# A change to a kernel

A Trainium2 kernel in raw Bass for eight cores. Each change is traced through the code before it is run; then its result is given, and at the end why.

## The inputs

From the reference program:

~~~python
kernel_name = 'mk_seq_preln_d1_jaxref_2048_480d27'
~~~

The reference program's inputs, by name, type and shape, before any split over the cores:

~~~text
L0_attn_u: float32 [1, 8192, 2048]
L0_attn_A_factors: float32 [8, 2, 2]
L0_attn_W_b_rank: float32 [2048, 64]
L0_attn_W_b_state: float32 [64, 256]
L0_attn_W_c_rank: float32 [256, 64]
L0_attn_W_c_model: float32 [64, 2048]
L0_attn_D_vec: float32 [2048]
L0_ffn_gate_w: int32 [8192, 2048]
L0_ffn_gate_scale: float32 [8192]
L0_ffn_up_w: int32 [8192, 2048]
L0_ffn_up_scale: float32 [8192]
L0_ffn_down_w: int32 [2048, 8192]
L0_ffn_down_scale: float32 [2048]
~~~

## The kernel

This version passes the check below.

~~~python
import numpy as np
import concourse.bass as bass
import concourse.mybir as mybir
from concourse.bass_utils import run_bass_kernel_spmd
from contextlib import ExitStack
F32 = mybir.dt.float32
BF16 = mybir.dt.bfloat16
F16 = mybir.dt.float16
U8 = mybir.dt.uint8
AF = mybir.ActivationFunctionType
ALU = mybir.AluOpType
NCORE = 8
T = 1024
H = 512
KC = 16
D = 2048
NG = 4
NP = 8
UG = 3 * NP
NU = NG * UG
WB = NP * 128
NX = 8
NR = 4
NW = 3
EPS = 1e-5
def build_nc():
    nc = bass.Bass("TRN2", target_bir_lowering=False)
    u_in = nc.dram_tensor("u_in", [D, T], F32, kind="ExternalInput")
    w_d = nc.dram_tensor("w_d", [NU, 128, 4 * WB], U8, kind="ExternalInput")
    wbr_d = nc.dram_tensor("wbr_d", [128, KC * 64], F32, kind="ExternalInput")
    wbs_d = nc.dram_tensor("wbs_d", [64, 256], F32, kind="ExternalInput")
    wcr_d = nc.dram_tensor("wcr_d", [128, 128], F32, kind="ExternalInput")
    wcm_d = nc.dram_tensor("wcm_d", [64, D], F32, kind="ExternalInput")
    dv_d = nc.dram_tensor("dv_d", [128, KC], F32, kind="ExternalInput")
    dvr_d = nc.dram_tensor("dvr_d", [1, D], F32, kind="ExternalInput")
    af_d = nc.dram_tensor("af_d", [1, 32], F32, kind="ExternalInput")
    gsc_d = nc.dram_tensor("gsc_d", [128, 64], F32, kind="ExternalInput")
    usc_d = nc.dram_tensor("usc_d", [128, 64], F32, kind="ExternalInput")
    dsc_d = nc.dram_tensor("dsc_d", [128, KC], F32, kind="ExternalInput")
    out_d = nc.dram_tensor("out_d", [D, T], F32, kind="ExternalOutput")
    ctx = ExitStack()
    sb = lambda name, shape, dt: ctx.enter_context(nc.sbuf_tensor(name, shape, dt))
    sem = lambda name: ctx.enter_context(nc.semaphore(name))
    with nc.sbuf_tensor("xln", [128, KC * T], BF16) as xln:
        pass
    xh = sb("xh", [128, KC * T], F16)
    early = ExitStack()
    sbe = lambda name, shape, dt: early.enter_context(nc.sbuf_tensor(name, shape, dt))
    xsq = sbe("xsq", [128, 4 * T], BF16)
    diag = sbe("diag", [128, 2 * D], BF16)
    var_sb = sbe("var_sb", [128, T], F32)
    t3w = sbe("t3w", [65, D], BF16)
    early.close()
    xt = sb("xt", [128, 3 * NP * H], F16)
    w0 = sb("w0", [128, 7 * WB], F16)
    w1 = sb("w1", [128, 7 * WB], F16)
    early = ExitStack()
    with nc.sbuf_tensor("wbr_f", [128, KC * 64], F32) as wbr_f:
        pass
    tmp_sb = sbe("tmp_sb", [128, 2 * T], BF16)
    wbr_c = sbe("wbr_c", [128, KC * 128], BF16)
    t3x = sbe("t3x", [65, T], BF16)
    t1_sb = sbe("t1_sb", [64, T], BF16)
    mub = sbe("mub", [128, T], BF16)
    early.close()
    w2 = sb("w2", [128, 7 * WB], F16)
    w_sb = (w0, w1, w2)
    with nc.sbuf_tensor("x_sb", [128, KC * T], F32) as x_sb:
        pass
    hb = sb("hb", [128, 7 * NP * H], BF16)
    sg_sb = sb("sg_sb", [128, 4 * H], F32)
    early = ExitStack()
    q0_sb = sbe("q0_sb", [64, 256], F32)
    q1_sb = sbe("q1_sb", [64, 256], F32)
    qt_sb = sbe("qt_sb", [128, 128], F32)
    wcr_sb = sbe("wcr_sb", [128, 128], F32)
    onesf = sbe("onesf", [128, 128], F32)
    ident = sbe("ident", [128, 128], F32)
    early.close()
    ts0 = sb("ts0", [128, 4 * H], F32)
    ts1 = sb("ts1", [128, 4 * H], F32)
    ts_sb = (ts0, ts1)
    raw_sb = [sb(f"raw{i}", [128, 4 * WB], U8) for i in range(NR)]
    gs_sb = sb("gs_sb", [128, 64], F32)
    us_sb = sb("us_sb", [128, 64], F32)
    ds_sb = sb("ds_sb", [128, KC], F32)
    rb = sb("rb", [128, T], BF16)
    af_sb = sb("af_sb", [64, 32], F32)
    g_sb = sb("g_sb", [64, 64], BF16)
    dv_sb = sb("dv_sb", [128, KC], F32)
    dvh_sb = sb("dvh_sb", [128, KC], BF16)
    dvl_sb = sb("dvl_sb", [128, KC], F32)
    onesb = sb("onesb", [128, 128], BF16)
    eps_sb = sb("eps_sb", [128, 1], F32)
    n128 = sb("n128", [128, 1], F32)
    bank = [ctx.enter_context(nc.psum_tensor(f"bank{i}", [128, T], F32)) for i in range(4)]
    MU, SQ, Y0, Y1 = bank
    Y = (Y0, Y1)
    small = Y1
    PB = ((bank[0][:, 0:H], bank[0][:, H:T], bank[1][:, 0:H], bank[1][:, H:T]),
          (bank[2][:, 0:H], bank[2][:, H:T], bank[3][:, 0:H], bank[3][:, H:T]))
    x_in = [sem(f"x_in{q}") for q in range(NX)]
    af_in = sem("af_in")
    wbr_in = sem("wbr_in")
    att_in = sem("att_in")
    t3w_in = sem("t3w_in")
    scl_in = sem("scl_in")
    raw_in = [sem(f"raw_in{i}") for i in range(NR)]
    ident_set = sem("ident_set")
    ones_set = sem("ones_set")
    bfly = sem("bfly")
    wmean_mm = sem("wmean_mm")
    wbr_cent = sem("wbr_cent")
    qt_mm = sem("qt_mm")
    qt_cp = sem("qt_cp")
    g_mm = sem("g_mm")
    g_cp = sem("g_cp")
    dvs_done = sem("dvs_done")
    diag_done = sem("diag_done")
    x_cast = sem("x_cast")
    x_sq = sem("x_sq")
    ln1_mm = sem("ln1_mm")
    t1_mm = sem("t1_mm")
    t1_cp = sem("t1_cp")
    t3_mm = sem("t3_mm")
    mu_sq = sem("mu_sq")
    var_done = sem("var_done")
    ln_done = sem("ln_done")
    r_done = sem("r_done")
    t3_done = sem("t3_done")
    xr_done = sem("xr_done")
    y_mm = sem("y_mm")
    x1_done = sem("x1_done")
    x1_bf = sem("x1_bf")
    x1_sq = sem("x1_sq")
    ln2_mm = sem("ln2_mm")
    mu_neg = sem("mu_neg")
    xm_done = sem("xm_done")
    xln_done = sem("xln_done")
    x1_st = sem("x1_st")
    xt_done = sem("xt_done")
    conv0 = sem("conv0")
    conv = sem("conv")
    s_done = sem("s_done")
    std_half = sem("std_half")
    std_gate = sem("std_gate")
    std_up = sem("std_up")
    std_silu = sem("std_silu")
    p1_mm = sem("p1_mm")
    p6_mm = sem("p6_mm")
    p7_mm = sem("p7_mm")
    p5_mm = sem("p5_mm")
    p2_mm = sem("p2_mm")
    p4_mm = sem("p4_mm")
    p3_mm = sem("p3_mm")
    p1_cp = sem("p1_cp")
    u2_done = sem("u2_done")
    u3_done = sem("u3_done")
    c22_done = sem("c22_done")
    c21_done = sem("c21_done")
    c12_done = sem("c12_done")
    c11_rd = sem("c11_rd")
    silu_done = sem("silu_done")
    h_done = sem("h_done")
    t_done = sem("t_done")
    ds_done = sem("ds_done")
    out_st = [sem("out_st0"), sem("out_st1")]
    u_v = u_in[:, :].rearrange("(k p) s -> p k s", p=128)
    out_v = out_d[:, :].rearrange("(k p) s -> p k s", p=128)
    x_v = x_sb[:, :].rearrange("p (k s) -> p k s", s=T)
    def xk(k, lo=0, hi=T):
        return x_sb[:, k * T + lo:k * T + hi]
    def xlnk(k, lo=0, hi=T):
        return xln[:, k * T + lo:k * T + hi]
    def xhk(k):
        return xh[:, k * T:(k + 1) * T]
    def half(hh):
        return hh * H, (hh + 1) * H
    def unit(n):
        gr, i = divmod(n + 2, UG)
        if i < 2 * NP:
            return gr, i % 2, i // 2
        return gr, 2, i - 2 * NP
    def c11_count(n):
        gr, what, j = unit(n)
        return 2 * NP * gr + (NP if what == 2 else 0) + j
    def pair_tiles(gr, j):
        return 2 * NP * gr + j, 2 * NP * gr + NP + j
    A11, A12, A22, S3, S1, S2, S4 = range(7)
    def wblk(n, b):
        return w_sb[(n + 2) % NW][:, b * WB:(b + 1) * WB]
    def wk(n, b, k):
        return w_sb[(n + 2) % NW][:, b * WB + k * 128:b * WB + (k + 1) * 128]
    B11, T3, B21, B22, T1, T2, T4 = range(7)
    def hk(b, j):
        return hb[:, (b * NP + j) * H:(b * NP + j + 1) * H]
    def xk16(b, k):
        if b < T1:
            o = ((b // 2) * NP + k) * T + (b % 2) * H
            return xh[:, o:o + H]
        o = ((b - T1) * NP + k) * H
        return xt[:, o:o + H]
    def xall(b):
        if b < T1:
            v = xh[:, (b // 2) * NP * T:(b // 2 + 1) * NP * T]
            v = v.rearrange("p (k s) -> p k s", s=T)
            return v[:, :, (b % 2) * H:(b % 2 + 1) * H]
        v = xt[:, (b - T1) * NP * H:(b - T1 + 1) * NP * H]
        return v.rearrange("p (k s) -> p k s", s=H)
    C11, U2, P1, U3 = range(4)
    def ts(n, i):
        return ts_sb[n % 2][:, i * H:(i + 1) * H]
    def sg(i):
        return sg_sb[:, i * H:(i + 1) * H]
    with nc.Block() as blk:
        @blk.sync
        def _(y):
            per = KC // NX
            for q in range(NX):
                y.dma_start(x_v[:, per * q:per * (q + 1), :],
                            u_v[:, per * q:per * (q + 1), :]).then_inc(x_in[q], 16)
                if q == 3:
                    for u in range(2):
                        y.dma_start(raw_sb[u][:, :], w_d[u, :, :]).then_inc(raw_in[u], 16)
            for u in range(2, NR):
                y.dma_start(raw_sb[u][:, :], w_d[u, :, :]).then_inc(raw_in[u], 16)
            for c in range(KC):
                y.wait_ge(x1_done, c + 1)
                y.dma_start(out_v[:, c, :], xk(c)).then_inc(x1_st, 16)
            for u in range(NR, NU):
                if u < NR + 2:
                    y.wait_ge(conv0, 4 * (u - NR + 1))
                else:
                    y.wait_ge(conv, 2 * (u - NR - 1))
                y.dma_start(raw_sb[u % NR][:, :], w_d[u, :, :]).then_inc(raw_in[u % NR], 16)
        @blk.gpsimd
        def _(g):
            g.dma_start(t3w[0:64, :], wcm_d[:, :]).then_inc(t3w_in, 16)
            g.dma_start(t3w[64:65, :], dvr_d[:, :]).then_inc(t3w_in, 16)
            g.dma_start(gs_sb[:, :], gsc_d[:, :]).then_inc(scl_in, 16)
            g.dma_start(us_sb[:, :], usc_d[:, :]).then_inc(scl_in, 16)
            g.dma_start(ds_sb[:, :], dsc_d[:, :]).then_inc(scl_in, 16)
            g.wait_ge(ones_set, 1)
            g.affine_select(ident[:, :], onesf[:, :], pattern=[[1, 128]], base=0,
                            channel_multiplier=-1, compare_op=ALU.is_equal,
                            fill=0.0).then_inc(ident_set, 1)
            g.wait_ge(x1_st, 16 * KC)
            for gr in range(NG):
                for c in range(NP):
                    n = UG * gr + 2 * NP + c - 2
                    if gr > 0:
                        g.wait_ge(out_st[c % 2], 32 * ((gr - 1) * 4 + c // 2 + 1))
                    g.wait_ge(c11_rd, c11_count(n))
                    g.wait_ge(ds_done, 3 * (gr * NP + c + 1))
                    g.dma_start(out_v[:, c, :], ts_sb[n % 2][:, 0:2 * H],
                                accum_op=ALU.add).then_inc(out_st[c % 2], 16)
                    g.dma_start(out_v[:, NP + c, :], ts_sb[n % 2][:, 2 * H:4 * H],
                                accum_op=ALU.add).then_inc(out_st[c % 2], 16)
            for i in range(2):
                g.wait_ge(out_st[i], 32 * NG * NP // 2)
        @blk.tensor
        def _(t):
            t.wait_ge(wbr_in, 16)
            t.wait_ge(ones_set, 3)
            for k in range(KC):
                mm = t.matmul(small[:, 0:64], onesf[:, :], wbr_f[:, k * 64:(k + 1) * 64],
                              start=(k == 0), stop=(k == KC - 1))
            mm.then_inc(wmean_mm, 1)
            for k in range(KC):
                st, sp = (k == 0), (k == KC - 1)
                sq = (k % 4) * T
                t.wait_ge(x_cast, k + 1)
                if k == 0:
                    t.wait_ge(wbr_cent, 1)
                if k == 8:
                    t.wait_ge(ident_set, 1)
                    t.wait_ge(bfly, 16)
                    t.matmul(small[:, H:H + 64], q0_sb[:, 0:128], ident[0:64, 0:64],
                             start=True, stop=True)
                    t.matmul(small[:, H + 64:H + 128], q0_sb[:, 128:256], ident[0:64, 0:64],
                             start=True, stop=True).then_inc(qt_mm, 1)
                if k == 11:
                    t.wait_ge(att_in, 32)
                    t.wait_ge(qt_cp, 1)
                    t.matmul(small[0:64, 0:64], qt_sb[:, 0:64], wcr_sb[:, 0:64],
                             start=True, stop=False)
                    t.matmul(small[0:64, 0:64], qt_sb[:, 64:128], wcr_sb[:, 64:128],
                             start=False, stop=True).then_inc(g_mm, 1)
                for hh in range(2):
                    lo, hi = half(hh)
                    t.matmul(MU[:, lo:hi], onesb[:, :], xlnk(k, lo, hi), start=st, stop=sp)
                for hh in range(2):
                    lo, hi = half(hh)
                    mm = t.matmul(Y0[:, lo:hi], wbr_c[:, k * 128:(k + 1) * 128],
                                  xlnk(k, lo, hi), start=st, stop=sp)
                mm.then_inc(t1_mm, 1)
                t.wait_ge(x_sq, k + 1)
                for hh in range(2):
                    lo, hi = half(hh)
                    mm = t.matmul(SQ[:, lo:hi], onesb[:, :], xsq[:, sq + lo:sq + hi],
                                  start=st, stop=sp)
                mm.then_inc(ln1_mm, 1)
            t.wait_ge(g_cp, 1)
            for hh in range(2):
                lo, hi = half(hh)
                t.wait_ge(t1_cp, hh + 1)
                t.matmul(Y1[0:64, lo:hi], g_sb[:, :], t1_sb[:, lo:hi],
                         start=True, stop=True).then_inc(t3_mm, 1)
            t.wait_ge(diag_done, 32)
            t.wait_ge(t3w_in, 32)
            t.wait_ge(t3_done, 4)
            def sums2(k):
                st, sp = (k == 0), (k == KC - 1)
                sq = (k % 4) * T
                t.wait_ge(x1_bf, k + 1)
                for hh in range(2):
                    lo, hi = half(hh)
                    t.matmul(MU[:, lo:hi], onesb[:, :], xlnk(k, lo, hi), start=st, stop=sp)
                t.wait_ge(x1_sq, k + 1)
                for hh in range(2):
                    lo, hi = half(hh)
                    mm = t.matmul(SQ[:, lo:hi], onesb[:, :], xsq[:, sq + lo:sq + hi],
                                  start=st, stop=sp)
                mm.then_inc(ln2_mm, 1)
            for c in range(KC):
                t.wait_ge(xr_done, c + 1)
                if c >= 2:
                    t.wait_ge(x1_done, c - 1)
                cs = slice(c * 128, (c + 1) * 128)
                for hh in range(2):
                    lo, hi = half(hh)
                    t.matmul(Y[c % 2][:, lo:hi], t3w[:, cs], t3x[:, lo:hi],
                             start=True, stop=False)
                    t.matmul(Y[c % 2][:, lo:hi], diag[:, cs], xlnk(c, lo, hi),
                             start=False, stop=False)
                    mm = t.matmul(Y[c % 2][:, lo:hi], diag[:, D + c * 128:D + (c + 1) * 128],
                                  xlnk(c, lo, hi), start=False, stop=True)
                mm.then_inc(y_mm, 1)
                if c >= 2:
                    sums2(c - 2)
            sums2(KC - 2)
            sums2(KC - 1)
            t.wait_ge(conv0, 8)
            for k in range(KC):
                t.wait_ge(xln_done, k + 1)
                for i in range(4):
                    lo, hi = half(i % 2)
                    b = (A11, A12, S3, A22)[2 * (i // 2) + k // NP]
                    mm = t.matmul(PB[0][i], wk(-2, b, k % NP), xh[:, k * T + lo:k * T + hi],
                                  start=(k == 0), stop=(k == KC - 1))
                    if k == KC - 1:
                        mm.then_inc(std_gate, 1)
                    mm = t.matmul(PB[1][i], wk(-1, b, k % NP), xh[:, k * T + lo:k * T + hi],
                                  start=(k == 0), stop=(k == KC - 1))
                    if k == KC - 1:
                        mm.then_inc(std_up, 1)
                if k == NP - 1:
                    mm.then_inc(std_half, 1)
            for n in range(NU - 2):
                gr, what, j = unit(n)
                BA, BB, BC, BD = PB[n % 2]
                mv = hk if what == 2 else xk16
                fresh = what == 2 and j == 0
                t.wait_ge(conv, 2 * (n + 1))
                if n >= 2:
                    pgr, pwhat, pj = unit(n - 2)
                    if pwhat == 1:
                        t.wait_ge(h_done, 4 * (NP * pgr + pj) + 2)
                    else:
                        t.wait_ge(c11_rd, c11_count(n - 2))
                elif n == 0:
                    t.wait_ge(std_silu, 4)
                else:
                    t.wait_ge(h_done, 4)
                if fresh:
                    t.wait_ge(h_done, 4 * (NP * (gr + 1) - 1))
                for k in range(NP):
                    if fresh and k == NP - 1:
                        t.wait_ge(h_done, 4 * (NP * (gr + 1) - 1) + 2)
                    mm = t.matmul(BA, wk(n, A11, k), mv(B11, k), start=(k == 0), stop=(k == NP - 1))
                mm.then_inc(p1_mm, 1)
                t.wait_ge(s_done, 4 * n + 3)
                if n >= 2:
                    t.wait_ge(u2_done, n - 1)
                elif n == 0:
                    t.wait_ge(xt_done, 3)
                if fresh:
                    t.wait_ge(t_done, 4 * (NP * (gr + 1) - 1))
                for k in range(NP):
                    if fresh and k == NP - 1:
                        t.wait_ge(t_done, 4 * (NP * (gr + 1) - 1) + 3)
                    mm = t.matmul(BB, wk(n, S2, k), mv(T2, k), start=(k == 0), stop=(k == NP - 1))
                mm.then_inc(p6_mm, 1)
                if n >= 2:
                    t.wait_ge(c21_done, n - 1)
                for k in range(NP):
                    mm = t.matmul(BD, wk(n, S3, k), mv(T3, k), start=(k == 0), stop=(k == NP - 1))
                mm.then_inc(p7_mm, 1)
                if n >= 2:
                    t.wait_ge(c12_done, n - 1)
                for k in range(NP):
                    mm = t.matmul(BC, wk(n, S1, k), mv(T1, k), start=(k == 0), stop=(k == NP - 1))
                mm.then_inc(p5_mm, 1)
                t.wait_ge(p1_cp, n + 1)
                for k in range(NP):
                    mm = t.matmul(BA, wk(n, A12, k), mv(B21, k), start=False, stop=(k == NP - 1),
                                  skip_group_check=True)
                mm.then_inc(p2_mm, 1)
                t.wait_ge(u3_done, n + 1)
                if fresh:
                    t.wait_ge(t_done, 4 * NP * (gr + 1))
                elif n == 0:
                    t.wait_ge(xt_done, 4)
                for k in range(NP):
                    mm = t.matmul(BD, wk(n, A22, k), mv(T4, k), start=False, stop=(k == NP - 1),
                                  skip_group_check=True)
                mm.then_inc(p4_mm, 1)
                t.wait_ge(c22_done, n + 1)
                t.wait_ge(s_done, 4 * n + 4)
                for k in range(NP):
                    mm = t.matmul(BC, wk(n, S4, k), mv(B22, k), start=False, stop=(k == NP - 1),
                                  skip_group_check=True)
                mm.then_inc(p3_mm, 1)
        @blk.scalar
        def _(s):
            s.dma_start(af_sb[:, :], af_d[0:1, :].to_broadcast([64, 32])).then_inc(af_in, 16)
            s.dma_start(q0_sb[:, :], wbs_d[:, :]).then_inc(af_in, 16)
            s.dma_start(wbr_f[:, :], wbr_d[:, :]).then_inc(wbr_in, 16)
            s.dma_start(wcr_sb[:, :], wcr_d[:, :]).then_inc(att_in, 16)
            s.dma_start(dv_sb[:, :], dv_d[:, :]).then_inc(att_in, 16)
            s.wait_ge(ones_set, 3)
            for k in range(KC):
                s.wait_ge(x_in[k * NX // KC], 16)
                if k >= 4:
                    s.wait_ge(ln1_mm, k - 3)
                s.activation(xsq[:, (k % 4) * T:(k % 4 + 1) * T], xk(k),
                             AF.Square).then_inc(x_sq, 1)
                if 7 <= k < 15:
                    u, b = divmod(k - 7, 4)
                    s.wait_ge(raw_in[u], 16)
                    s.activation(wblk(u - 2, b), raw_sb[u][:, b * WB:(b + 1) * WB], AF.Identity,
                                 bias=n128[:, :]).then_inc(conv0, 1)
            def rstd(n, sums):
                s.wait_ge(sums, KC)
                for hh in range(2):
                    lo, hi = half(hh)
                    if n == 1:
                        s.wait_ge(r_done, 2)
                    s.activation(var_sb[:, lo:hi], MU[:, lo:hi],
                                 AF.Square).then_inc(mu_sq, 1)
                for hh in range(2):
                    lo, hi = half(hh)
                    s.wait_ge(var_done, 2 * n + hh + 1)
                    s.activation(var_sb[:, lo:hi], var_sb[:, lo:hi], AF.Ln,
                                 bias=eps_sb[:, :]).then_inc(ln_done, 1)
                for hh in range(2):
                    lo, hi = half(hh)
                    s.wait_ge(ln_done, 2 * n + hh + 1)
                    s.activation(rb[:, lo:hi], var_sb[:, lo:hi], AF.Exp,
                                 scale=-0.5).then_inc(r_done, 1)
            rstd(0, ln1_mm)
            for c in range(KC):
                s.wait_ge(x1_done, c + 1)
                s.copy(xlnk(c), xk(c)).then_inc(x1_bf, 1)
                if c >= 4:
                    s.wait_ge(ln2_mm, c - 3)
                s.activation(xsq[:, (c % 4) * T:(c % 4 + 1) * T], xk(c),
                             AF.Square).then_inc(x1_sq, 1)
            rstd(1, ln2_mm)
            s.wait_ge(scl_in, 48)
            s.wait_ge(xln_done, KC)
            s.wait_ge(x1_st, 16 * KC)
            def convert(n, b):
                if b == 0:
                    s.wait_ge(raw_in[(n + 2) % NR], 16 * ((n + 2) // NR + 1))
                    if n >= NW:
                        s.wait_ge(p3_mm, n - NW + 1)
                    elif n == 1:
                        s.wait_ge(std_gate, 4)
                    elif n == 2:
                        s.wait_ge(std_up, 4)
                s.activation(w_sb[(n + 2) % NW][:, b * WB:(b + 2) * WB],
                             raw_sb[(n + 2) % NR][:, b * WB:(b + 2) * WB], AF.Identity,
                             bias=n128[:, :]).then_inc(conv, 1)
            convert(0, 0)
            convert(0, 2)
            for i in range(4):
                m = pair_tiles(0, 0)[i // 2]
                s.wait_ge(std_gate, i + 1)
                s.activation(sg(i), PB[0][i], AF.Silu,
                             scale=gs_sb[:, m:m + 1]).then_inc(std_silu, 1)
            convert(1, 0)
            convert(1, 2)
            for n in range(NU - 2):
                gr, what, j = unit(n)
                BA = PB[n % 2][0]
                s.wait_ge(p1_mm, n + 1)
                if n >= 2:
                    s.wait_ge(c12_done, n - 1)
                    pgr, pwhat, pj = unit(n - 2)
                    if pwhat == 1:
                        s.wait_ge(h_done, 4 * (NP * pgr + pj + 1))
                    if pwhat == 2:
                        s.wait_ge(out_st[n % 2], 32 * (4 * pgr + pj // 2 + 1))
                s.copy(ts(n, P1), BA).then_inc(p1_cp, 1)
                if n + 2 < NU - 2:
                    convert(n + 2, 0)
                    convert(n + 2, 2)
                if what == 1:
                    continue
                if what == 0:
                    m, m2 = pair_tiles(gr, j)
                    fn, sc1, sc2 = AF.Silu, gs_sb[:, m:m + 1], gs_sb[:, m2:m2 + 1]
                    o11, o12, o21, o22 = sg(0), sg(1), sg(2), sg(3)
                    made = silu_done
                    s.wait_ge(h_done, 4 * (NP * gr + j))
                else:
                    fn, sc1, sc2 = AF.Identity, ds_sb[:, j:j + 1], ds_sb[:, NP + j:NP + j + 1]
                    o11, o12, o21, o22 = ts(n, C11), ts(n, U2), ts(n, P1), ts(n, U3)
                    made = ds_done
                s.wait_ge(c22_done, n + 1)
                s.activation(o22, o22, fn, scale=sc2).then_inc(made, 1)
                s.wait_ge(p2_mm, n + 1)
                s.activation(o11, BA, fn, scale=sc1).then_inc(c11_rd, 1)
                s.wait_ge(c21_done, n + 1)
                s.activation(o21, o21, fn, scale=sc2).then_inc(made, 1)
                s.wait_ge(c12_done, n + 1)
                s.activation(o12, o12, fn, scale=sc1).then_inc(made, 1)
        @blk.vector
        def _(v):
            v.memset(onesf[:, :], 1.0).then_inc(ones_set, 1)
            v.memset(onesb[:, :], 1.0 / D)
            v.memset(eps_sb[:, :], EPS)
            v.memset(n128[:, :], -128.0)
            v.memset(wbr_c[:, :].rearrange("p (k r) -> p k r", r=128)[:, :, 64:128], 0.0)
            v.drain().then_inc(ones_set, 2)
            qs = (q0_sb, q1_sb)
            def butterfly(lvl):
                a, b = 1 << lvl, 128 >> lvl
                src = qs[lvl % 2][:, :].rearrange("p (a i b) -> p a i b", a=a, i=2, b=b)
                dst = qs[(lvl + 1) % 2][:, :].rearrange("p (a i b) -> p a i b", a=a, i=2, b=b)
                if lvl > 0:
                    v.wait_ge(bfly, 2 * lvl)
                for j in range(2):
                    col = lvl * 4 + j
                    v.tensor_scalar_mul(dst[:, :, j, :], src[:, :, 0, :], af_sb[:, col:col + 1])
                v.drain()
                for j in range(2):
                    col = lvl * 4 + 2 + j
                    v.scalar_tensor_tensor(dst[:, :, j, :], src[:, :, 1, :],
                                           af_sb[:, col:col + 1], dst[:, :, j, :],
                                           ALU.mult, ALU.add).then_inc(bfly, 1)
            for k in range(KC):
                v.wait_ge(x_in[k * NX // KC], 16)
                v.tensor_copy(xlnk(k), xk(k)).then_inc(x_cast, 1)
                if k in (0, 2, 4, 6):
                    v.wait_ge(af_in, 32)
                    butterfly(k)
                    butterfly(k + 1)
                if k == 1:
                    v.wait_ge(wmean_mm, 1)
                    v.scalar_tensor_tensor(
                        wbr_c[:, :].rearrange("p (k r) -> p k r", r=128)[:, :, 0:64],
                        small[:, 0:64].unsqueeze(1).to_broadcast([128, KC, 64]), -1.0 / D,
                        wbr_f[:, :].rearrange("p (k r) -> p k r", r=64),
                        ALU.mult, ALU.add).then_inc(wbr_cent, 1)
                if k == 9:
                    v.wait_ge(qt_mm, 1)
                    v.tensor_copy(qt_sb[:, :], small[:, H:H + 128]).then_inc(qt_cp, 1)
                if k == 5:
                    v.wait_ge(att_in, 32)
                    v.tensor_copy(dvh_sb[:, :], dv_sb[:, :]).then_inc(dvs_done, 1)
                if k == 7:
                    v.wait_ge(dvs_done, 1)
                    v.tensor_sub(dvl_sb[:, :], dv_sb[:, :], dvh_sb[:, :]).then_inc(dvs_done, 1)
                if k == 12:
                    v.wait_ge(g_mm, 1)
                    v.tensor_copy(g_sb[:, :], small[0:64, 0:64]).then_inc(g_cp, 1)
                if k >= 8:
                    v.wait_ge(ident_set, 1)
                    v.wait_ge(dvs_done, 2)
                    for c in (2 * (k - 8), 2 * (k - 8) + 1):
                        v.tensor_scalar_mul(diag[:, c * 128:(c + 1) * 128], ident[:, :],
                                            dv_sb[:, c:c + 1]).then_inc(diag_done, 1)
                        v.tensor_scalar_mul(diag[:, D + c * 128:D + (c + 1) * 128], ident[:, :],
                                            dvl_sb[:, c:c + 1]).then_inc(diag_done, 1)
            v.wait_ge(t1_mm, KC)
            for hh in range(2):
                lo, hi = half(hh)
                v.tensor_copy(t1_sb[:, lo:hi], Y0[0:64, lo:hi]).then_inc(t1_cp, 1)
            for hh in range(2):
                lo, hi = half(hh)
                v.wait_ge(mu_sq, hh + 1)
                v.tensor_sub(var_sb[:, lo:hi], SQ[:, lo:hi], var_sb[:, lo:hi]).then_inc(var_done, 1)
            for hh in range(2):
                lo, hi = half(hh)
                v.wait_ge(r_done, hh + 1)
                v.wait_ge(t3_mm, hh + 1)
                v.tensor_mul(t3x[0:64, lo:hi], Y1[0:64, lo:hi], rb[0:64, lo:hi]).then_inc(t3_done, 1)
                v.scalar_tensor_tensor(t3x[64:65, lo:hi], MU[64:65, lo:hi], -1.0,
                                       rb[64:65, lo:hi], ALU.mult, ALU.mult).then_inc(t3_done, 1)
            for c in range(KC + 1):
                if c < KC:
                    v.tensor_mul(xlnk(c), xlnk(c), rb[:, :]).then_inc(xr_done, 1)
                if c >= 1:
                    v.wait_ge(y_mm, c)
                    v.tensor_add(xk(c - 1), xk(c - 1), Y[(c - 1) % 2][:, :]).then_inc(x1_done, 1)
            v.wait_ge(ln2_mm, KC)
            for hh in range(2):
                lo, hi = half(hh)
                v.wait_ge(mu_sq, 2 + hh + 1)
                v.tensor_sub(var_sb[:, lo:hi], SQ[:, lo:hi], var_sb[:, lo:hi]).then_inc(var_done, 1)
            v.tensor_scalar_mul(mub[:, :], MU[:, :], -1.0).then_inc(mu_neg, 1)
            v.wait_ge(mu_neg, 1)
            for k in range(KC + 1):
                if k < KC:
                    if k >= 2:
                        v.wait_ge(xln_done, k - 1)
                    v.tensor_add(tmp_sb[:, (k % 2) * T:(k % 2 + 1) * T], xlnk(k),
                                 mub[:, :]).then_inc(xm_done, 1)
                if k >= 1:
                    v.wait_ge(xm_done, k)
                    v.wait_ge(r_done, 4)
                    v.tensor_mul(xhk(k - 1), tmp_sb[:, ((k - 1) % 2) * T:((k - 1) % 2 + 1) * T],
                                 rb[:, :]).then_inc(xln_done, 1)
            def x_sum(o, a, op, b):
                v.tensor_tensor(xall(o), xall(a), xall(b), op).then_inc(xt_done, 1)
            def w_s1(n):
                v.wait_ge(conv, 2 * (n + 1))
                v.tensor_add(wblk(n, S1), wblk(n, S3), wblk(n, A22)).then_inc(s_done, 1)
            def w_s3(n):
                v.tensor_sub(wblk(n, S3), wblk(n, A11), wblk(n, S3)).then_inc(s_done, 1)
            def w_s2(n):
                v.wait_ge(s_done, 4 * n + 1)
                v.tensor_sub(wblk(n, S2), wblk(n, S1), wblk(n, A11)).then_inc(s_done, 1)
            def w_s4(n):
                v.wait_ge(s_done, 4 * n + 3)
                v.tensor_sub(wblk(n, S4), wblk(n, A12), wblk(n, S2)).then_inc(s_done, 1)
            def h_tile(o, j, src, m, i):
                v.scalar_tensor_tensor(hk(o, j), src, us_sb[:, m:m + 1], sg(i),
                                       ALU.mult, ALU.mult).then_inc(h_done, 1)
            def h_sums(gr, j):
                n0 = NP * gr + j
                v.wait_ge(h_done, 4 * (n0 + 1))
                v.tensor_sub(hk(T1, j), hk(T3, j), hk(B11, j)).then_inc(t_done, 1)
                v.tensor_sub(hk(T3, j), hk(B22, j), hk(T3, j)).then_inc(t_done, 1)
                v.wait_ge(t_done, 4 * n0 + 1)
                v.tensor_sub(hk(T2, j), hk(B22, j), hk(T1, j)).then_inc(t_done, 1)
                v.wait_ge(t_done, 4 * n0 + 3)
                v.tensor_sub(hk(T4, j), hk(B21, j), hk(T2, j)).then_inc(t_done, 1)
            v.wait_ge(xln_done, KC)
            x_sum(T1, T3, ALU.subtract, B11)
            v.wait_ge(std_half, 1)
            x_sum(T3, B22, ALU.subtract, T3)
            w_s1(0)
            w_s3(0)
            v.wait_ge(xt_done, 1)
            x_sum(T2, B22, ALU.subtract, T1)
            w_s2(0)
            w_s4(0)
            v.wait_ge(xt_done, 3)
            x_sum(T4, B21, ALU.subtract, T2)
            v.wait_ge(scl_in, 48)
            v.wait_ge(x1_st, 16 * KC)
            for i, o in ((3, B22), (0, B11), (2, B21), (1, T3)):
                v.wait_ge(std_up, i + 1)
                v.wait_ge(std_silu, i + 1)
                h_tile(o, 0, PB[1][i], pair_tiles(0, 0)[i // 2], i)
            h_sums(0, 0)
            for n in range(NU - 2):
                gr, what, j = unit(n)
                BA, BB, BC, BD = PB[n % 2]
                last = n == NU - 3
                m, m2 = pair_tiles(gr, j)
                o22, o21, o12 = ((sg(3), sg(2), sg(1)) if what == 0 else
                                 (ts(n, U3), ts(n, P1), ts(n, U2)))
                hb_n = NP * gr + j
                v.wait_ge(p6_mm, n + 1)
                v.wait_ge(p1_cp, n + 1)
                v.tensor_add(ts(n, U2), BB, ts(n, P1)).then_inc(u2_done, 1)
                if what != 1 and not last:
                    w_s1(n + 1)
                elif what == 1:
                    w_s3(n + 1)
                v.wait_ge(p7_mm, n + 1)
                v.wait_ge(u2_done, n + 1)
                v.tensor_add(ts(n, U3), BD, ts(n, U2)).then_inc(u3_done, 1)
                if what != 1 and not last:
                    w_s3(n + 1)
                elif what == 1:
                    w_s2(n + 1)
                v.wait_ge(p5_mm, n + 1)
                v.wait_ge(u3_done, n + 1)
                v.tensor_add(o22, BC, ts(n, U3)).then_inc(c22_done, 1)
                if what != 1 and not last:
                    w_s2(n + 1)
                if what == 0:
                    w_s1(n + 2)
                if what != 1 and not last:
                    w_s4(n + 1)
                if what == 1:
                    if j == 0:
                        v.wait_ge(p3_mm, UG * gr - 2)
                    v.wait_ge(silu_done, 3 * (hb_n - 1) + 1)
                    v.wait_ge(c22_done, n + 1)
                    h_tile(B22, j, o22, m2, 3)
                    v.wait_ge(p2_mm, n + 1)
                    v.wait_ge(c11_rd, c11_count(n - 1))
                    h_tile(B11, j, BA, m, 0)
                    w_s4(n + 1)
                v.wait_ge(p4_mm, n + 1)
                v.tensor_add(o21, BD, ts(n, U2)).then_inc(c21_done, 1)
                if what == 1:
                    v.wait_ge(silu_done, 3 * (hb_n - 1) + 2)
                    v.wait_ge(c21_done, n + 1)
                    h_tile(B21, j, o21, m2, 2)
                v.wait_ge(p3_mm, n + 1)
                v.tensor_add(o12, BC, ts(n, U2)).then_inc(c12_done, 1)
                if what == 1:
                    v.wait_ge(silu_done, 3 * (hb_n - 1) + 3)
                    v.wait_ge(c12_done, n + 1)
                    h_tile(T3, j, o12, m, 1)
                    h_sums(gr, j)
    ctx.close()
    return nc
_NC_CACHE = None
def kernel(L0_attn_u, L0_attn_A_factors, L0_attn_W_b_rank, L0_attn_W_b_state,
           L0_attn_W_c_rank, L0_attn_W_c_model, L0_attn_D_vec,
           L0_ffn_gate_w, L0_ffn_gate_scale, L0_ffn_up_w, L0_ffn_up_scale,
           L0_ffn_down_w, L0_ffn_down_scale):
    global _NC_CACHE
    u = np.asarray(L0_attn_u)
    uT = np.ascontiguousarray(u[0].T)
    gate = np.asarray(L0_ffn_gate_w)
    up = np.asarray(L0_ffn_up_w)
    down = np.asarray(L0_ffn_down_w)
    def lobyte(a):
        return np.ascontiguousarray(
            a.view(np.uint8).reshape(a.shape + (4,))[..., 0])
    def blocks(a, rows, rows2, lo, mid, hi):
        def blk(r, lo, hi):
            return a[r * 128:(r + 1) * 128, lo:hi].reshape(128, NP, 128).transpose(2, 1, 0)
        four = [blk(rows, lo, mid), blk(rows, mid, hi), blk(rows2, mid, hi), blk(rows2, lo, mid)]
        return np.stack(four, axis=1).reshape(128, 4 * WB)
    gate, up, down = lobyte(gate), lobyte(up), lobyte(down)
    units = []
    for gr in range(NG):
        for j in range(NP):
            m, m2 = 2 * NP * gr + j, 2 * NP * gr + NP + j
            units.append(blocks(gate, m, m2, 0, D // 2, D))
            units.append(blocks(up, m, m2, 0, D // 2, D))
        lo = 2 * WB * gr
        for c in range(NP):
            units.append(blocks(down, c, NP + c, lo, lo + WB, lo + 2 * WB))
    w_p = np.ascontiguousarray(np.stack(units))
    wbr_p = np.ascontiguousarray(
        np.asarray(L0_attn_W_b_rank).reshape(KC, 128, 64).transpose(1, 0, 2)
    ).reshape(128, KC * 64)
    wbs_p = np.ascontiguousarray(np.asarray(L0_attn_W_b_state))
    wcr_p = np.ascontiguousarray(
        np.asarray(L0_attn_W_c_rank).reshape(2, 128, 64).transpose(1, 0, 2)
    ).reshape(128, 128)
    wcm_p = np.ascontiguousarray(np.asarray(L0_attn_W_c_model))
    dv_p = np.ascontiguousarray(np.asarray(L0_attn_D_vec).reshape(KC, 128).T)
    dvr_p = np.ascontiguousarray(np.asarray(L0_attn_D_vec).reshape(1, D))
    af_p = np.ascontiguousarray(np.asarray(L0_attn_A_factors).reshape(1, 32))
    gs_p = np.ascontiguousarray(np.asarray(L0_ffn_gate_scale).reshape(64, 128).T)
    us_p = np.ascontiguousarray(np.asarray(L0_ffn_up_scale).reshape(64, 128).T)
    ds_p = np.ascontiguousarray(np.asarray(L0_ffn_down_scale).reshape(KC, 128).T)
    if _NC_CACHE is None:
        _NC_CACHE = build_nc()
    nc = _NC_CACHE
    shared = {
        "w_d": w_p,
        "wbr_d": wbr_p, "wbs_d": wbs_p, "wcr_d": wcr_p, "wcm_d": wcm_p,
        "dv_d": dv_p, "dvr_d": dvr_p, "af_d": af_p,
        "gsc_d": gs_p, "usc_d": us_p, "dsc_d": ds_p,
    }
    in_maps = []
    for c in range(NCORE):
        m = dict(shared)
        m["u_in"] = np.ascontiguousarray(uT[:, c * T:(c + 1) * T])
        in_maps.append(m)
    res = run_bass_kernel_spmd(nc, in_maps, core_ids=list(range(NCORE)))
    outT = np.concatenate([res.results[c]["out_d"] for c in range(NCORE)], axis=1)
    return np.ascontiguousarray(outT.T).reshape(1, 8192, 2048).astype(np.float32)
~~~

## The check

Each version is built for the chip and then run in the instruction-level simulator with its race detector on. The run must end, and the outputs must be finite and agree with the reference within bounds. A version can fail by a data race, a semaphore race, a deadlock, NaN or inf, wrong values, a read of memory that it has not written, or a refusal by the build. The simulator fills memory that was never written with NaN and refuses most reads of bytes that still belong to an earlier tile.

## Change 1, to the kernel above

~~~diff
--- before.py
+++ after.py
@@ -165,6 +165,9 @@
     t_done = sem("t_done")
     ds_done = sem("ds_done")
     out_st = [sem("out_st0"), sem("out_st1")]
+    last_in = [sem("last_in0"), sem("last_in1")]
+    last_w = sem("last_w")
+    last_st = sem("last_st")
     u_v = u_in[:, :].rearrange("(k p) s -> p k s", p=128)
     out_v = out_d[:, :].rearrange("(k p) s -> p k s", p=128)
     x_v = x_sb[:, :].rearrange("p (k s) -> p k s", s=T)
@@ -176,6 +179,10 @@
         return xh[:, k * T:(k + 1) * T]
     def half(hh):
         return hh * H, (hh + 1) * H
+    def quarter(q):
+        return q * H // 2, (q + 1) * H // 2
+    def last_c(n, q):
+        return PB[n % 2][2][:, 0:H // 2] if q == 0 else PB[(n + 1) % 2][0][:, H // 2:H]
     def unit(n):
         gr, i = divmod(n + 2, UG)
         if i < 2 * NP:
@@ -233,6 +240,23 @@
                 else:
                     y.wait_ge(conv, 2 * (u - NR - 1))
                 y.dma_start(raw_sb[u % NR][:, :], w_d[u, :, :]).then_inc(raw_in[u % NR], 16)
+            y.wait_ge(out_st[1], 32 * 4 * (NG - 1))
+            y.wait_ge(h_done, 4 * NP * NG)
+            for i in range(2):
+                y.dma_start(sg_sb[:, 2 * i * H:2 * (i + 1) * H],
+                            out_v[:, (i + 1) * NP - 1, :]).then_inc(last_in[i], 16)
+            n = NU - 3
+            y.wait_ge(c22_done, n + 2)
+            y.dma_start(out_v[:, KC - 1, H:T], sg(3)).then_inc(last_st, 16)
+            y.wait_ge(c11_rd, c11_count(n))
+            y.dma_start(out_v[:, NP - 1, 0:H], sg(0)).then_inc(last_st, 16)
+            y.wait_ge(c21_done, n + 1)
+            y.dma_start(out_v[:, KC - 1, 0:H], sg(2)).then_inc(last_st, 16)
+            for q in range(2):
+                lo, hi = quarter(q)
+                y.wait_ge(c12_done, n + 1 + q)
+                y.dma_start(out_v[:, NP - 1, H + lo:H + hi], sg(1)[:, lo:hi]).then_inc(last_st, 16)
+            y.wait_ge(last_st, 80)
         @blk.gpsimd
         def _(g):
             g.dma_start(t3w[0:64, :], wcm_d[:, :]).then_inc(t3w_in, 16)
@@ -248,6 +272,8 @@
             for gr in range(NG):
                 for c in range(NP):
                     n = UG * gr + 2 * NP + c - 2
+                    if n == NU - 3:
+                        continue
                     if gr > 0:
                         g.wait_ge(out_st[c % 2], 32 * ((gr - 1) * 4 + c // 2 + 1))
                     g.wait_ge(c11_rd, c11_count(n))
@@ -257,7 +283,7 @@
                     g.dma_start(out_v[:, NP + c, :], ts_sb[n % 2][:, 2 * H:4 * H],
                                 accum_op=ALU.add).then_inc(out_st[c % 2], 16)
             for i in range(2):
-                g.wait_ge(out_st[i], 32 * NG * NP // 2)
+                g.wait_ge(out_st[i], 32 * (NG * NP // 2 - i))
         @blk.tensor
         def _(t):
             t.wait_ge(wbr_in, 16)
@@ -398,9 +424,19 @@
                 mm.then_inc(p7_mm, 1)
                 if n >= 2:
                     t.wait_ge(c12_done, n - 1)
-                for k in range(NP):
-                    mm = t.matmul(BC, wk(n, S1, k), mv(T1, k), start=(k == 0), stop=(k == NP - 1))
-                mm.then_inc(p5_mm, 1)
+                if n == NU - 3:
+                    t.wait_ge(c11_rd, c11_count(n - 1))
+                    for q in range(2):
+                        lo, hi = quarter(q)
+                        for k in range(NP):
+                            mm = t.matmul(last_c(n, q), wk(n, S1, k), mv(T1, k)[:, lo:hi],
+                                          start=(k == 0), stop=(k == NP - 1))
+                        mm.then_inc(p5_mm, 1)
+                else:
+                    for k in range(NP):
+                        mm = t.matmul(BC, wk(n, S1, k), mv(T1, k), start=(k == 0),
+                                      stop=(k == NP - 1))
+                    mm.then_inc(p5_mm, 1)
                 t.wait_ge(p1_cp, n + 1)
                 for k in range(NP):
                     mm = t.matmul(BA, wk(n, A12, k), mv(B21, k), start=False, stop=(k == NP - 1),
@@ -417,10 +453,20 @@
                 mm.then_inc(p4_mm, 1)
                 t.wait_ge(c22_done, n + 1)
                 t.wait_ge(s_done, 4 * n + 4)
-                for k in range(NP):
-                    mm = t.matmul(BC, wk(n, S4, k), mv(B22, k), start=False, stop=(k == NP - 1),
-                                  skip_group_check=True)
-                mm.then_inc(p3_mm, 1)
+                if n == NU - 3:
+                    for q in range(2):
+                        lo, hi = quarter(q)
+                        t.wait_ge(c22_done, n + 1 + q)
+                        for k in range(NP):
+                            mm = t.matmul(last_c(n, q), wk(n, S4, k), mv(B22, k)[:, lo:hi],
+                                          start=False, stop=(k == NP - 1),
+                                          skip_group_check=True)
+                        mm.then_inc(p3_mm, 1)
+                else:
+                    for k in range(NP):
+                        mm = t.matmul(BC, wk(n, S4, k), mv(B22, k), start=False,
+                                      stop=(k == NP - 1), skip_group_check=True)
+                    mm.then_inc(p3_mm, 1)
         @blk.scalar
         def _(s):
             s.dma_start(af_sb[:, :], af_d[0:1, :].to_broadcast([64, 32])).then_inc(af_in, 16)
@@ -506,7 +552,7 @@
                 if n + 2 < NU - 2:
                     convert(n + 2, 0)
                     convert(n + 2, 2)
-                if what == 1:
+                if what == 1 or n == NU - 3:
                     continue
                 if what == 0:
                     m, m2 = pair_tiles(gr, j)
@@ -667,10 +713,45 @@
                 v.wait_ge(std_silu, i + 1)
                 h_tile(o, 0, PB[1][i], pair_tiles(0, 0)[i // 2], i)
             h_sums(0, 0)
+            def last_add(o, src, c, sem_of):
+                v.scalar_tensor_tensor(sg(o), src, ds_sb[:, c:c + 1], sg(o),
+                                       ALU.mult, ALU.add).then_inc(sem_of, 1)
+            def last_unit(n):
+                BA, BB, BC, BD = PB[n % 2]
+                v.wait_ge(p6_mm, n + 1)
+                v.wait_ge(p1_cp, n + 1)
+                v.tensor_add(ts(n, U2), BB, ts(n, P1)).then_inc(u2_done, 1)
+                v.wait_ge(last_in[0], 16)
+                v.wait_ge(u2_done, n + 1)
+                last_add(1, ts(n, U2), NP - 1, last_w)
+                v.wait_ge(p7_mm, n + 1)
+                v.tensor_add(ts(n, U3), BD, ts(n, U2)).then_inc(u3_done, 1)
+                v.wait_ge(last_in[1], 16)
+                last_add(2, ts(n, U2), KC - 1, last_w)
+                v.wait_ge(u3_done, n + 1)
+                last_add(3, ts(n, U3), KC - 1, last_w)
+                v.wait_ge(last_w, 3)
+                for q in range(2):
+                    lo, hi = quarter(q)
+                    v.wait_ge(p5_mm, n + 1 + q)
+                    v.scalar_tensor_tensor(sg(3)[:, lo:hi], last_c(n, q), ds_sb[:, KC - 1:KC],
+                                           sg(3)[:, lo:hi], ALU.mult, ALU.add).then_inc(c22_done, 1)
+                v.wait_ge(p2_mm, n + 1)
+                last_add(0, BA, NP - 1, c11_rd)
+                v.wait_ge(p4_mm, n + 1)
+                last_add(2, BD, KC - 1, c21_done)
+                for q in range(2):
+                    lo, hi = quarter(q)
+                    v.wait_ge(p3_mm, n + 1 + q)
+                    v.scalar_tensor_tensor(sg(1)[:, lo:hi], last_c(n, q), ds_sb[:, NP - 1:NP],
+                                           sg(1)[:, lo:hi], ALU.mult, ALU.add).then_inc(c12_done, 1)
             for n in range(NU - 2):
                 gr, what, j = unit(n)
                 BA, BB, BC, BD = PB[n % 2]
                 last = n == NU - 3
+                if last:
+                    last_unit(n)
+                    continue
                 m, m2 = pair_tiles(gr, j)
                 o22, o21, o12 = ((sg(3), sg(2), sg(1)) if what == 0 else
                                  (ts(n, U3), ts(n, P1), ts(n, U2)))
@@ -678,25 +759,25 @@
                 v.wait_ge(p6_mm, n + 1)
                 v.wait_ge(p1_cp, n + 1)
                 v.tensor_add(ts(n, U2), BB, ts(n, P1)).then_inc(u2_done, 1)
-                if what != 1 and not last:
+                if what != 1:
                     w_s1(n + 1)
                 elif what == 1:
                     w_s3(n + 1)
                 v.wait_ge(p7_mm, n + 1)
                 v.wait_ge(u2_done, n + 1)
                 v.tensor_add(ts(n, U3), BD, ts(n, U2)).then_inc(u3_done, 1)
-                if what != 1 and not last:
+                if what != 1:
                     w_s3(n + 1)
                 elif what == 1:
                     w_s2(n + 1)
                 v.wait_ge(p5_mm, n + 1)
                 v.wait_ge(u3_done, n + 1)
                 v.tensor_add(o22, BC, ts(n, U3)).then_inc(c22_done, 1)
-                if what != 1 and not last:
+                if what != 1:
                     w_s2(n + 1)
                 if what == 0:
                     w_s1(n + 2)
-                if what != 1 and not last:
+                if what != 1:
                     w_s4(n + 1)
                 if what == 1:
                     if j == 0:
~~~

### Trace

**1. Hunks.**
- Four semaphores: `last_in[0..1]`, `last_w`, `last_st`.
- `quarter` gives columns 0:256 and 256:512. `last_c(93,0)` is `PB[1][2][:,0:256]`; `last_c(93,1)` is `PB[0][0][:,256:512]`.
- sync: two loads of output rows 7 and 15 into `sg_sb`, five stores, and waits on `out_st[1]`, `h_done`, `c22_done`, `c11_rd`, `c21_done`, `c12_done`.
- gpsimd: skips n=93; the final wait becomes 512 and 480.
- tensor: unit 93 splits P5 and P3 into two column halves in two PSUM banks.
- scalar: unit 93 ends after the P1 copy.
- vector: `last_unit(93)` replaces the ordinary body; `not last` guards go.

**2. Index of the special unit.** `NU - 3` is 93; `divmod(95, 24)` = (3, 23), so gr=3, what=2, j=7. The banks are `PB[1]`. On gpsimd, `24*3+16+7-2` = 93 occurs only at gr=3, c=7, so exactly one pair of accumulating DMAs disappears. `c11_count(93)` = 48+8+7 = 63 and `c11_count(92)` = 62. Scalar adds 7 gate counts in group 0, 8 in the other three, and 31 down counts: 7+24+31 = 62. The vector's `last_add(0, BA, ..., c11_rd)` makes 63. The counts agree.

**3. Does 384 on `out_st[1]` really mean rows 7 and 15 are settled?** Odd c gives 32 per trip, four per group, so three groups give 384 and group 2's c=7 is the twelfth pair. DMAs on one semaphore may finish out of order, and gpsimd's own wait for gr=3, c=1 is only 32*(8+0+1) = 288. Could that thirteenth pair fill the count early? Scalar at n=71 sees unit 69 (gr 2, what 2, j 7) and waits `out_st[1]` for 32*(8+3+1) = 384 before its P1 copy. The gr=3, c=1 pair needs `ds_done` 3*26 = 78, which scalar only produces at n=87. So no later increment exists until the first 24 DMAs have fully landed. The x1 stores preceded all accumulates through `x1_st`.

**4. Is `sg_sb` free for the loads?** `h_done` 128 = 4*8*4 is all h tiles, the last in unit 85. Those tiles are the final readers of `sg`, each waiting for its silu or `c11_rd` write, and down units use `ts`. The load overwrites nothing live. Layout: the first load puts row 7 in sg(0), sg(1); the second puts row 15 in sg(2), sg(3). That matches the old `ts` order C11, C12 and C21, C22, and scales 7 and 15 match `ds_sb[:, j]` and `ds_sb[:, NP+j]`.

**5. P5 on PE.** Bank size: `PB` entries are 512 fp32, exactly one 2 KiB bank, so the two halves sit in different banks. q=0 into `PB[1][2]`: `c12_done` 92 covers unit 91's last reader. q=1 into `PB[0][0]`: this was BA of unit 92. Its readers are the P1 copy and scalar's o11 activation; the added `t.wait_ge(c11_rd, c11_count(n - 1))` = 62 is the second of these, and scalar is FIFO. Each half starts with `start=True`, which the Trainium skill says clears bits over the whole bank; neither bank holds another open group, since unit 92's BA is finished. Then P3 with `start=False` adds onto the columns that P5 wrote.

**6. Counters on the split.** p5_mm: 93 before, then 94, 95; vector waits 94, 95. c22_done: 94, 95; PE waits 94 then 94, 95; sync waits 95. p3_mm and c12_done likewise 94, 95. Does any older wait get met early? `convert` asks p3_mm for at most 93-3+1 = 91; scalar's largest c12_done wait is 93, at n=92. Neither of these reaches the new values.

**7. Bank conflicts in the tail.** While vector reads q=0 in `PB[1][2]`, PE may write `PB[0][0]` (P5 q=1), `PB[1][0]` (P2) or `PB[1][3]` (P4). P3 q=0 rewrites `PB[1][2]` only after c22_done 94; vector may then be reading `PB[0][0]`. P3 q=1 waits for 95. The vector's read of BA follows p2_mm 94, and of BD follows p4_mm 94. P4's write into BD waits for `u3_done` 94, the earlier read. Always different banks or a wait.

**8. Vector hazards on itself.** The Trainium skill warns that a DVE read after a DVE write needs a semaphore. U2 is waited by `u2_done` before use; U3 by `u3_done`; the first writes of sg(1), sg(2), sg(3) by `last_w` 3 before any second use. sg(0) has only the DMA as earlier writer, and `last_in[0]` was waited. Operands: fp32 in SBUF or PSUM, at most one PSUM input, all from partition 0; `ds_sb` was covered by the vector's `scl_in` 48.

**9. Arithmetic.** Old: C12=(BC+U2), C21=(BD+U2), C22=(P5+U3), C11=BA, scaled and accumulated to DRAM. New: sg1 += U2·s7, then (P5+P3)·s7; sg2 += U2·s15, then BD·s15; sg3 += U3·s15, then P5·s15; sg0 += BA·s7. The final BC is still P5+P3, as before. Only fp32 rounding differs.

**10. `ts` reuse at unit 93.** Scalar waits `out_st[1]` for 32*(12+2+1) = 480 before writing P1; c=1,3,5 of group 3 bring 384+96 = 480, and no more come. U2 and U3 follow p1_cp 94. The gpsimd final waits, 512 and 480, equal what is issued.

**11. Could the cross-engine `c11_rd` be a semaphore race?** The vector's increment follows p2_mm 94, which PE issues after it has seen 62. So value 62 is always scalar's and 63 always the vector's.

**12. Deadlock?** Vector needs `last_in` before U3, and PE's P4 needs U3. The loads need `h_done` 128 and 384, both finished long before; the w_d loop ahead of them on sync waits for conv up to 2*90 = 180, i.e. conversion of unit 89. PE's P5 wait for 62 depends on p2 of unit 92, already issued, and c22_done 93. P2 needs p1_cp 94, after scalar's c12_done 93 wait, which PE's unit-92 P3 feeds. No cycle. `ds_done` stops at 93, and the last wait is 3*31 = 93.

**13. Stores.** Each store waits for its final sg write. Each row load was complete before vector touched its part of sg, so overwriting DRAM is ordered after them. Five stores give `last_st` 80.

**14. Weighing.** No fault emerged. The riskiest new access is P5's second half into `PB[0][0]`, still owned by unit 92, closed by `t.wait_ge(c11_rd, c11_count(n - 1))`; next is the row reload, closed by 384 together with scalar's wait at n=71. The forecast is that the version passes.

Verdict before the run: it passes the check (chance of passing: 90 in 100).

### Result

The version passed the check. It also gave the right result on a Trainium2 chip.

## Why change 1 passed

A near version failed with a data race:

~~~text
PsumBankConflict: PSUM bank conflict (core 0): DVE READ(bank1) and the earlier PE WRITE(bank1) both use PSUM bank 2, partitions 0-31, and nothing orders them: the earlier instruction is PE instruction #470 and engine DVE is only synchronized with PE instructions through #462.
Prior Instruction I-1042 :  PE Matmult out=[dt.float32@bank1_set+256:[[1024, 128], [1, 256]]] in=[dt.float16@xh_set+16128:[[16384, 128], [1, 256]], dt.float16@w2_set+7040:[[7168, 128], [1, 128]]] start_tensor_calc=False stop_tensor_calc=True tile_size=(128, 128) tile_position=(0, 0)  update:S[p3_mm]++1
[cut]
~~~

From that version to this one (the hunks that bear on the fault; 9 others are left out):

~~~diff
--- before.py
+++ after.py
@@ -179,4 +182,6 @@
     def quarter(q):
         return q * H // 2, (q + 1) * H // 2
+    def last_c(n, q):
+        return PB[n % 2][2][:, 0:H // 2] if q == 0 else PB[(n + 1) % 2][0][:, H // 2:H]
     def unit(n):
         gr, i = divmod(n + 2, UG)
@@ -401,7 +425,17 @@
                 if n >= 2:
                     t.wait_ge(c12_done, n - 1)
-                for k in range(NP):
-                    mm = t.matmul(BC, wk(n, S1, k), mv(T1, k), start=(k == 0), stop=(k == NP - 1))
-                mm.then_inc(p5_mm, 1)
+                if n == NU - 3:
+                    t.wait_ge(c11_rd, c11_count(n - 1))
+                    for q in range(2):
+                        lo, hi = quarter(q)
+                        for k in range(NP):
+                            mm = t.matmul(last_c(n, q), wk(n, S1, k), mv(T1, k)[:, lo:hi],
+                                          start=(k == 0), stop=(k == NP - 1))
+                        mm.then_inc(p5_mm, 1)
+                else:
+                    for k in range(NP):
+                        mm = t.matmul(BC, wk(n, S1, k), mv(T1, k), start=(k == 0),
+                                      stop=(k == NP - 1))
+                    mm.then_inc(p5_mm, 1)
                 t.wait_ge(p1_cp, n + 1)
                 for k in range(NP):
@@ -420,9 +454,17 @@
                 t.wait_ge(c22_done, n + 1)
                 t.wait_ge(s_done, 4 * n + 4)
-                for q in range(2):
-                    lo, hi = quarter(q)
+                if n == NU - 3:
+                    for q in range(2):
+                        lo, hi = quarter(q)
+                        t.wait_ge(c22_done, n + 1 + q)
+                        for k in range(NP):
+                            mm = t.matmul(last_c(n, q), wk(n, S4, k), mv(B22, k)[:, lo:hi],
+                                          start=False, stop=(k == NP - 1),
+                                          skip_group_check=True)
+                        mm.then_inc(p3_mm, 1)
+                else:
                     for k in range(NP):
-                        mm = t.matmul(BC[:, lo:hi], wk(n, S4, k), mv(B22, k)[:, lo:hi],
-                                      start=False, stop=(k == NP - 1), skip_group_check=True)
+                        mm = t.matmul(BC, wk(n, S4, k), mv(B22, k), start=False,
+                                      stop=(k == NP - 1), skip_group_check=True)
                     mm.then_inc(p3_mm, 1)
         @blk.scalar
@@ -672,8 +714,43 @@
                 h_tile(o, 0, PB[1][i], pair_tiles(0, 0)[i // 2], i)
             h_sums(0, 0)
+            def last_add(o, src, c, sem_of):
+                v.scalar_tensor_tensor(sg(o), src, ds_sb[:, c:c + 1], sg(o),
+                                       ALU.mult, ALU.add).then_inc(sem_of, 1)
+            def last_unit(n):
+                BA, BB, BC, BD = PB[n % 2]
+                v.wait_ge(p6_mm, n + 1)
+                v.wait_ge(p1_cp, n + 1)
+                v.tensor_add(ts(n, U2), BB, ts(n, P1)).then_inc(u2_done, 1)
+                v.wait_ge(last_in[0], 16)
+                v.wait_ge(u2_done, n + 1)
+                last_add(1, ts(n, U2), NP - 1, last_w)
+                v.wait_ge(p7_mm, n + 1)
+                v.tensor_add(ts(n, U3), BD, ts(n, U2)).then_inc(u3_done, 1)
+                v.wait_ge(last_in[1], 16)
+                last_add(2, ts(n, U2), KC - 1, last_w)
+                v.wait_ge(u3_done, n + 1)
+                last_add(3, ts(n, U3), KC - 1, last_w)
+                v.wait_ge(last_w, 3)
+                for q in range(2):
+                    lo, hi = quarter(q)
+                    v.wait_ge(p5_mm, n + 1 + q)
+                    v.scalar_tensor_tensor(sg(3)[:, lo:hi], last_c(n, q), ds_sb[:, KC - 1:KC],
+                                           sg(3)[:, lo:hi], ALU.mult, ALU.add).then_inc(c22_done, 1)
+                v.wait_ge(p2_mm, n + 1)
+                last_add(0, BA, NP - 1, c11_rd)
+                v.wait_ge(p4_mm, n + 1)
+                last_add(2, BD, KC - 1, c21_done)
+                for q in range(2):
+                    lo, hi = quarter(q)
+                    v.wait_ge(p3_mm, n + 1 + q)
+                    v.scalar_tensor_tensor(sg(1)[:, lo:hi], last_c(n, q), ds_sb[:, NP - 1:NP],
+                                           sg(1)[:, lo:hi], ALU.mult, ALU.add).then_inc(c12_done, 1)
             for n in range(NU - 2):
                 gr, what, j = unit(n)
                 BA, BB, BC, BD = PB[n % 2]
                 last = n == NU - 3
+                if last:
+                    last_unit(n)
+                    continue
                 m, m2 = pair_tiles(gr, j)
                 o22, o21, o12 = ((sg(3), sg(2), sg(1)) if what == 0 else
@@ -719,9 +796,6 @@
                     v.wait_ge(c21_done, n + 1)
                     h_tile(B21, j, o21, m2, 2)
-                for q in range(2):
-                    lo, hi = quarter(q)
-                    v.wait_ge(p3_mm, 2 * n + q + 1)
-                    add = v.tensor_add(o12[:, lo:hi], BC[:, lo:hi], ts(n, U2)[:, lo:hi])
-                add.then_inc(c12_done, 1)
+                v.wait_ge(p3_mm, n + 1)
+                v.tensor_add(o12, BC, ts(n, U2)).then_inc(c12_done, 1)
                 if what == 1:
                     v.wait_ge(silu_done, 3 * (hb_n - 1) + 3)
~~~

The easiest place to break was the split P3 of unit 93: vector consumes half 0 while PE writes half 1. It holds because `last_c` gives the halves different PSUM banks, `PB[1][2]` and `PB[0][0]`.

The near version split P3 of every unit inside one bank: `BC[:, lo:hi]`, with the vector read behind `v.wait_ge(p3_mm, 2 * n + q + 1)`. The printed matmul writes `bank1_set+256` with weights `w2_set+7040` and data `xh_set+16128`. These recount to S4, B22, k=7, q=1 of a unit whose number is a multiple of six; the 406 matmuls before unit 0 and the 64 in it make #470 the last of unit 0. PE #470 lies eight matmuls after #462, the last one vector had waited for, and the wait of the q=1 half would cover #470, so the reader is the q=0 half of `v.tensor_add(o12[:, lo:hi], BC[:, lo:hi], ...)`. The columns are disjoint, but the message names one PSUM bank. The PSUM page gives the same rule: disjoint columns of one bank and quadrant still collide.

This version restores the undivided P3 and `v.wait_ge(p3_mm, n + 1)` for the other units, and splits only the last, across banks. Borrowing `PB[0][0]` is safe because `t.wait_ge(c11_rd, c11_count(n - 1))` waits for 62, scalar's final read of unit 92's BA. `t.wait_ge(c22_done, n + 1 + q)` keeps each P3 half behind vector's read of its P5 half.

The trace in hindsight. The forecast was right. Steps 5 and 7 decided it: two banks, the wait for 62, and `c22_done` 94 and 95. Step 7's "Always different banks or a wait" never names the pair the near run broke, vector's read of P3 half 0 against PE's write of half 1; here those are `PB[1][2]` and `PB[0][0]`.

Step 8 is false in "sg(0) has only the DMA as earlier writer": scalar also wrote it for the 32 gate tiles. Sync's `h_done` 128 wait before the load makes this harmless. The other counts recount correctly: 62 and 63, 384, 480, 180, 93 and 80.

The result settles the open doubts over `out_st[1]`, the shared `c11_rd` and deadlock for the simulator run; the chip run separately gave the right result.

To carry over. When a PSUM accumulation is split so that one half is drained while the other is written, check that the halves lie in different banks, since disjoint columns are not enough. Then check that the borrowed bank's last reader is waited for before the first write.
